# A change to a kernel

A Trainium2 kernel in Tile. Each change is traced through the code before it is run; then its result is given, and at the end why.

## The inputs

The reference program's inputs, by name, type and shape:

~~~text
L0_attn_x: float32 [4, 512, 256]
L0_attn_wq: float32 [2048, 256]
L0_attn_wk: float32 [512, 256]
L0_attn_wv: float32 [512, 256]
L0_attn_wo: float32 [256, 2048]
L0_attn_key_weights: float32 [16]
L0_ffn_router_w: float32 [256, 8]
L0_ffn_router_b: float32 [8]
L0_ffn_expert_w: float32 [8, 256, 256]
L0_ffn_expert_b: float32 [8, 256]
L0_ffn_proj_w: float32 [256, 256]
L0_ffn_proj_b: float32 [256]
L0_ffn_norm_w: float32 [256]
~~~

## The kernel

This version passes the check below.

~~~python
import math
from contextlib import ExitStack
import concourse.bass as bass
import concourse.tile as tile
from concourse import mybir
from concourse.masks import make_causal_mask, make_identity, make_upper_triangular
from concourse._compat import with_exitstack
F32 = mybir.dt.float32
I32 = mybir.dt.int32
AF = mybir.ActivationFunctionType
ALU = mybir.AluOpType
AX = mybir.AxisListType
P = 128
B = 4
S = 512
D = 256
H = 16
KV = 4
G = H // KV
HD = 128
E = 8
NC = D // P
NT = S // P
HALF = HD // 2
BL = 32
NB = P // BL
PARTS = ((0, 1), (2,), (3,))
GB = 2
NK = GB * NT
SLOTS = 2 * NK + E - 1
PAIRS = (SLOTS + 1) // 2
LN_EPS = 1e-5
RMS_EPS = 1e-6
LOWEST = -3.0e38
def macaron_kernel(outer: tile.TileContext, *args):
    outer.close()
    outer.compile()
    with tile.TileContext(outer.nc, schedule_with_timeline_sim=True) as tc:
        macaron(tc, *args)
@with_exitstack
def macaron(ctx: ExitStack, tc: tile.TileContext, x, wq, wk, wv, wo, key_weights, router_w, router_b,
                   expert_w, expert_b, proj_w, proj_b, norm_w, cos, sin, ramp, out):
    nc = tc.nc
    const = ctx.enter_context(tc.tile_pool(name="const", bufs=1))
    work = ctx.enter_context(tc.tile_pool(name="work", bufs=2))
    small = ctx.enter_context(tc.tile_pool(name="small", bufs=3))
    psum = ctx.enter_context(tc.tile_pool(name="psum", bufs=2, space=bass.MemoryType.PSUM))
    dram = ctx.enter_context(tc.tile_pool(name="dram", bufs=1, space=bass.MemoryType.DRAM))
    xs = [const.tile([P, NT, D], F32, tag=f"x{b}", name=f"x{b}") for b in range(B)]
    rw = const.tile([P, NC, E], F32, tag="rw", name="rw")
    rb = const.tile([P, E], F32, tag="rb", name="rb")
    rmp = const.tile([P, E], F32, tag="rmp", name="rmp")
    pw = const.tile([P, NC, D], F32, tag="pw", name="pw")
    pb = const.tile([P, D], F32, tag="pb", name="pb")
    nw = const.tile([P, D], F32, tag="nw", name="nw")
    wq_sb = const.tile([P, NC, H * HD], F32, tag="wq", name="wq_sb")
    wk_sb = const.tile([P, NC, KV * HD], F32, tag="wk", name="wk_sb")
    wv_sb = const.tile([P, NC, KV * HD], F32, tag="wv", name="wv_sb")
    wo_sb = const.tile([P, H, D], F32, tag="wo", name="wo_sb")
    kws = const.tile([P, H], F32, tag="kws", name="kws")
    cos_sb = const.tile([P, S], F32, tag="cos", name="cos_sb")
    sin_sb = const.tile([P, S], F32, tag="sin", name="sin_sb")
    def load_x(b):
        nc.sync.dma_start(xs[b], x[b * S : (b + 1) * S, :].rearrange("(t p) d -> p t d", p=P))
    load_x(0)
    nc.scalar.dma_start(rw, router_w.rearrange("(c p) e -> p c e", p=P))
    nc.scalar.dma_start(rb, router_b.partition_broadcast(P))
    nc.scalar.dma_start(rmp, ramp.partition_broadcast(P))
    places = [
        const.tile([P, NB * sum(t + 1 for t in ts), G * BL], F32, tag=f"turned{i}", name=f"turned{i}")
        for i, ts in enumerate(PARTS)
    ]
    def experts(who, bias_queue):
        room = [places[2][:, :8, :], places[2][:, 8:, :], places[0][:, :8, :], places[1][:, :8, :]]
        ews = [r.rearrange("p (e c h) x -> p e c (h x)", e=2, c=NC) for r in room]
        eb = work.tile([P, E, D], F32, tag="prT", name=f"eb_{who}")
        for j in range(4):
            for c in range(NC):
                e = 2 * j
                nc.sync.dma_start(
                    ews[j][:, :, c, :],
                    expert_w[e : e + 2, c * P : (c + 1) * P, :].rearrange("e p f -> p e f"),
                )
        bias_queue.dma_start(
            eb.rearrange("p e f -> p (e f)"), expert_b.rearrange("e f -> (e f)").partition_broadcast(P)
        )
        return ews, eb
    dense = {0: experts(0, nc.scalar)}
    nc.scalar.dma_start(pw, proj_w.rearrange("(c p) f -> p c f", p=P))
    nc.scalar.dma_start(pb, proj_b.partition_broadcast(P))
    nc.scalar.dma_start(nw, norm_w.partition_broadcast(P))
    for b in range(1, B):
        load_x(b)
    nc.sync.dma_start(wk_sb, wk.rearrange("(c p) n -> p c n", p=P))
    nc.sync.dma_start(wv_sb, wv.rearrange("(c p) n -> p c n", p=P))
    nc.sync.dma_start(cos_sb, cos)
    nc.sync.dma_start(sin_sb, sin)
    nc.sync.dma_start(kws, key_weights.partition_broadcast(P))
    nc.sync.dma_start(wq_sb, wq.rearrange("(c p) n -> p c n", p=P))
    nc.sync.dma_start(wo_sb, wo)
    wb = dram.tile([E, P, NC + 1, D], F32, tag="wb", name="wb")
    for i in range(E // 2):
        nc.sync.dma_start(
            wb[2 * i : 2 * i + 2, :, :NC, :].rearrange("e p c f -> p e (c f)"),
            dense[0][0][i].rearrange("p e c f -> p e (c f)"),
        )
    nc.sync.dma_start(wb[:, :, NC, :].rearrange("e p f -> p e f"), dense[0][1])
    ident = const.tile([P, P], F32, tag="ident", name="ident")
    make_identity(nc, ident)
    mask = const.tile([P, S], F32, tag="mask", name="mask")
    nc.gpsimd.memset(mask[:, : S - BL], 0.0)
    for a in range(NB):
        make_causal_mask(nc, mask[a * BL : (a + 1) * BL, S - BL :], mask_val=LOWEST)
    mhalf = const.tile([P, NT], F32, tag="mhalf", name="mhalf")
    nc.gpsimd.memset(mhalf, -0.5)
    before = const.tile([P, P], F32, tag="before", name="before")
    make_upper_triangular(nc, before, val=1.0, diag=False)
    ones = const.tile([P, P], F32, tag="ones", name="ones")
    nc.gpsimd.memset(ones, 1.0)
    tri = const.tile([P, E, E], F32, tag="tri", name="tri")
    nc.gpsimd.memset(tri, 1.0)
    nc.gpsimd.affine_select(
        out=tri, in_=tri, compare_op=ALU.is_gt, fill=0.0, base=0, pattern=[[1, E], [-1, E]], channel_multiplier=0
    )
    count = const.tile([P, P], F32, tag="count", name="count")
    nc.gpsimd.iota(count, pattern=[[1, P]], base=0, channel_multiplier=0, allow_small_or_imprecise_dtypes=True)
    tens = const.tile([P, NK], F32, tag="tens", name="tens")
    nc.gpsimd.iota(tens, pattern=[[P, NK]], base=0, channel_multiplier=0, allow_small_or_imprecise_dtypes=True)
    token = const.tile([P, NK], F32, tag="token", name="token")
    nc.gpsimd.iota(token, pattern=[[P, NK]], base=0, channel_multiplier=1, allow_small_or_imprecise_dtypes=True)
    nc.gpsimd.tensor_scalar_mul(nw, nw, 0.5)
    nc.gpsimd.tensor_scalar_mul(kws, kws, 1.0 / math.sqrt(HD))
    def layernorm(b, xn, who):
        mv = small.tile([P, NT, 2], F32, tag="mv", name=f"mv_{who}")
        rstd = small.tile([P, NT], F32, tag="rstd", name=f"rstd_{who}")
        for t in range(NT):
            st = small.tile([P, nc.vector.BN_STATS_DIM], F32, tag="st", name=f"st_{who}_{t}")
            nc.vector.bn_stats(st, xs[b][:, t, :])
            nc.vector.bn_aggr(mv[:, t, :], st)
        nc.gpsimd.tensor_scalar_add(rstd, mv[:, :, 1], LN_EPS)
        nc.gpsimd.tensor_tensor(rstd, rstd, mhalf, ALU.pow)
        yield
        for t in range(NT):
            nc.vector.tensor_scalar(
                xn[:, t, :], xs[b][:, t, :], mv[:, t, 0:1], rstd[:, t : t + 1], ALU.subtract, ALU.mult
            )
        yield
    def transposed(xn, xnT, who):
        for c in range(NC):
            pt = psum.tile([P, S], F32, tag="pt", name=f"ptx_{who}_{c}")
            for t in range(NT):
                nc.tensor.transpose(pt[:, t * P : (t + 1) * P], xn[:, t, c * P : (c + 1) * P], ident)
            nc.scalar.copy(xnT[c], pt)
    def ffn_route(f, b, group=None):
        who = f"f{f}_{b}"
        k = NT * (b - group.first) if group else 0
        if group:
            xn = work.tile([P, NT, D], F32, tag="xf", name=f"xn_{who}", bufs=1)
            xnT = [work.tile([P, 2, NC, P], F32, tag="xT", name=f"xnT_{who}_{c}") for c in range(NC)]
            xnT = [a.rearrange("p a c q -> p (a c q)") for a in xnT]
        else:
            both = work.tile([P, 2, NT * D], F32, tag="v", name=f"xn_{who}")
            xn = both[:, 0, :].rearrange("p (t d) -> p t d", d=D)
            xnT = [both[:, 1, c * S : (c + 1) * S] for c in range(NC)]
        yield from layernorm(b, xn, who)
        transposed(xn, xnT, who)
        if group:
            rows = slice(k * P, (k + NT) * P)
            nc.gpsimd.dma_start(group.xn[rows, :].rearrange("(t p) d -> p t d", p=P), xn)
        yield
        pl = psum.tile([P, NT, E], F32, tag="pj", name=f"pl_{who}")
        for t in range(NT):
            for c in range(NC):
                nc.tensor.matmul(
                    pl[:, t, :], xnT[c][:, t * P : (t + 1) * P], rw[:, c, :], start=(c == 0), stop=(c == NC - 1)
                )
        yield
        def st8(n):
            return small.tile([P, NT, E], F32, tag=n, name=f"{n}_{who}", bufs=1)
        def st1(n):
            return small.tile([P, NT], F32, tag=n, name=f"{n}_{who}", bufs=1)
        def wide(a):
            return a.unsqueeze(2).to_broadcast([P, NT, E])
        ramp_b = rmp.unsqueeze(1).to_broadcast([P, NT, E])
        def pick(values, n):
            top, last = st1(f"top{n}"), st1(f"last{n}")
            hit = group.hits[:, n - 1, k : k + NT, :] if group else st8(f"hit{n}")
            nc.vector.tensor_reduce(top, values, AX.X, ALU.max)
            nc.vector.tensor_tensor(hit, values, wide(top), ALU.is_equal)
            nc.vector.tensor_tensor(hit, hit, ramp_b, ALU.mult)
            nc.vector.tensor_reduce(last, hit, AX.X, ALU.max)
            nc.vector.tensor_tensor(hit, hit, wide(last), ALU.is_equal)
            return top, hit
        lg, rest = st8("lg"), st8("rest")
        nc.vector.tensor_tensor(lg, pl, rb.unsqueeze(1).to_broadcast([P, NT, E]), ALU.add)
        top1, hit1 = pick(lg, 1)
        nc.vector.scalar_tensor_tensor(rest, hit1, LOWEST, lg, ALU.mult, ALU.add)
        top2, hit2 = pick(rest, 2)
        e2, w1 = st1("e2"), st1("w1")
        nc.vector.tensor_tensor(e2, top2, top1, ALU.subtract)
        nc.scalar.activation(e2, e2, AF.Exp)
        for t in range(NT):
            nc.gpsimd.tensor_tensor(xn[:, t, :], xn[:, t, :], pb, ALU.add)
        yield
        nc.vector.tensor_scalar_add(w1, e2, 1.0)
        nc.vector.reciprocal(w1, w1)
        if group:
            nc.vector.tensor_scalar_mul(group.w[:, 0, k : k + NT], w1, 0.5)
            nc.vector.tensor_tensor(group.w[:, 1, k : k + NT], e2, group.w[:, 0, k : k + NT], ALU.mult)
            nc.vector.tensor_tensor(group.both[:, k : k + NT, :], hit1, hit2, ALU.add)
            for i in range(k, k + NT):
                nc.gpsimd.tensor_tensor(group.above[:, i + 1, :], group.above[:, i, :], group.both[:, i, :], ALU.add)
            nc.gpsimd.dma_start(group.res[rows, :].rearrange("(t p) d -> p t d", p=P), xn)
            return
        fw = st8("fw")
        nc.vector.tensor_tensor(e2, e2, w1, ALU.mult)
        nc.vector.tensor_tensor(hit1, hit1, wide(w1), ALU.mult)
        nc.vector.tensor_tensor(hit2, hit2, wide(e2), ALU.mult)
        nc.vector.tensor_tensor(fw, hit1, hit2, ALU.add)
        dense_routed[f, b] = xn, xnT, fw
    def ffn_experts(f, b, t, routed, weights):
        _, xnT, fw = routed
        ews, eb = weights
        who = f"f{f}_{b}_{t}"
        acc = work.tile([P, 2, D], F32, tag="ga", name=f"acc_{who}")[:, 0, :]
        for j in range(E // 2):
            ph = psum.tile([P, 2, D], F32, tag="sc", name=f"ph_{who}_{j}", bufs=3)
            for c in range(NC):
                nc.tensor.matmul(
                    ph, xnT[c][:, t * P : (t + 1) * P], ews[j][:, :, c, :],
                    start=(c == 0), stop=(c == NC - 1),
                )
            h = work.tile([P, 2, D], F32, tag="h", name=f"h_{who}_{j}")
            nc.vector.tensor_tensor(h, ph, eb[:, 2 * j : 2 * j + 2, :], ALU.add)
            s = work.tile([P, 2, D], F32, tag="tb", name=f"s_{who}_{j}", bufs=3)
            nc.scalar.activation(s, h, AF.Silu)
            for i in range(2):
                e = 2 * j + i
                if e == 0:
                    nc.vector.tensor_scalar_mul(acc, s[:, i, :], fw[:, t, 0:1])
                else:
                    nc.vector.scalar_tensor_tensor(acc, s[:, i, :], fw[:, t, e : e + 1], acc, ALU.mult, ALU.add)
        return acc
    class Group:
        def __init__(self, f, first):
            self.f, self.first = f, first
            self.xn = dram.tile([NK * P, D], F32, tag=f"xn{f}", name=f"xn_dram{f}")
            self.res = dram.tile([NK * P, D], F32, tag=f"res{f}", name=f"res{f}")
            self.rows = dram.tile([SLOTS * P, D], F32, tag=f"rows{f}", name=f"rows{f}")
            def kept(shape, n, dtype=F32):
                return small.tile(shape, dtype, tag=n, name=f"{n}_{f}", bufs=1)
            self.hits = kept([P, 2, NK, E], "hits")
            self.both = kept([P, NK, E], "both")
            self.above = kept([P, NK + 1, E], "above")
            self.w = kept([P, 2, NK], "w")
            self.slot = kept([P, 2, NK], "slot", I32)
            self.source = kept([P, SLOTS], "source", I32)
            self.expert = kept([1, SLOTS], "expert", I32)
            nc.gpsimd.memset(self.above[:, 0, :], 0.0)
    def ffn_slots(g):
        f = g.f
        def tmp(shape, n, dtype=F32):
            return small.tile(shape, dtype, tag=n, name=f"{n}_{f}", bufs=1)
        def wide(shape, n):
            return work.tile(shape, F32, tag="pr", name=f"{n}_{f}", bufs=5)
        rank = psum.tile([P, NK + 1, E], F32, tag="pj", name=f"rank_{f}")
        nc.tensor.matmul(rank[:, :NK, :], ones, g.above[:, :NK, :], start=True, stop=False)
        nc.tensor.matmul(rank[:, :NK, :], before, g.both, start=False, stop=True)
        nc.tensor.matmul(rank[:, NK, :], ones, g.above[:, NK, :], start=True, stop=True)
        yield
        more = wide([P, E, NK], "more")
        nc.vector.tensor_tensor(
            more, rank[:, NK, :].unsqueeze(2).to_broadcast([P, E, NK]),
            tens.unsqueeze(1).to_broadcast([P, E, NK]), ALU.is_gt,
        )
        tiles, base = tmp([P, E], "tiles"), tmp([P, E], "base")
        nc.vector.tensor_reduce(tiles, more, AX.X, ALU.add)
        sums = wide([P, E, E], "lower")
        nc.vector.tensor_tensor(sums, tiles.unsqueeze(1).to_broadcast([P, E, E]), tri, ALU.mult)
        nc.vector.tensor_reduce(base, sums, AX.X, ALU.add)
        pos = wide([P, NK, E], "pos")
        nc.vector.scalar_tensor_tensor(
            pos, base.unsqueeze(1).to_broadcast([P, NK, E]), float(P), rank[:, :NK, :], ALU.mult, ALU.add
        )
        sel = wide([P, 2, NK, E], "sel")
        for i in range(2):
            nc.vector.tensor_tensor(sel[:, i], g.hits[:, i], pos, ALU.mult)
        slot = tmp([P, 2, NK], "slotf")
        nc.vector.tensor_reduce(slot, sel, AX.X, ALU.add)
        nc.vector.tensor_copy(g.slot, slot)
        yield
        upto = wide([P, SLOTS, E], "upto")[0:1]
        nc.vector.tensor_tensor(
            upto, base[0:1, :].unsqueeze(1).to_broadcast([1, SLOTS, E]),
            count[0:1, :SLOTS].unsqueeze(2).to_broadcast([1, SLOTS, E]), ALU.is_le,
        )
        number = tmp([P, SLOTS], "number")[0:1]
        nc.vector.tensor_reduce(number, upto, AX.X, ALU.add)
        nc.vector.tensor_scalar_add(g.expert, number, -1.0)
        tile_i, place_i = tmp([P, 2, NK], "tilei", I32), tmp([P, 2, NK], "placei", I32)
        nc.vector.tensor_single_scalar(tile_i, g.slot, 7, ALU.logical_shift_right)
        nc.vector.tensor_single_scalar(place_i, g.slot, P - 1, ALU.bitwise_and)
        tile_f, place_f = tmp([P, 2, NK], "tilef"), tmp([P, 2, NK], "placef")
        nc.vector.tensor_copy(tile_f, tile_i)
        nc.vector.tensor_copy(place_f, place_i)
        yield
        source = psum.tile([P, SLOTS], F32, tag="pt", name=f"source_{f}")
        for i in range(2):
            inn = work.tile([P, NK, SLOTS], F32, tag="h", name=f"inn_{f}_{i}")
            nc.vector.tensor_tensor(
                inn, count[:, :SLOTS].unsqueeze(1).to_broadcast([P, NK, SLOTS]),
                tile_f[:, i, :].unsqueeze(2).to_broadcast([P, NK, SLOTS]), ALU.is_equal,
            )
            nc.vector.tensor_tensor(inn, inn, token.unsqueeze(2).to_broadcast([P, NK, SLOTS]), ALU.mult)
            for j in range(GB):
                at = work.tile([P, NT, P], F32, tag="pr", name=f"at_{f}_{i}_{j}", bufs=5)
                nc.vector.tensor_tensor(
                    at, count.unsqueeze(1).to_broadcast([P, NT, P]),
                    place_f[:, i, j * NT : (j + 1) * NT].unsqueeze(2).to_broadcast([P, NT, P]), ALU.is_equal,
                )
                for t in range(NT):
                    k = j * NT + t
                    nc.tensor.matmul(
                        source, at[:, t, :], inn[:, k, :], start=(i == 0 and k == 0), stop=(i == 1 and k == NK - 1)
                    )
                yield
        nc.vector.tensor_copy(g.source, source)
    def slots_pair(g, p):
        n = min(2, SLOTS - 2 * p)
        who = f"{g.f}_{p}"
        wts = []
        xg = work.tile([P, 2, D], F32, tag="xg", name=f"xg_{who}")
        for m in range(n):
            i = 2 * p + m
            e = nc.sync.value_load(g.expert[0:1, i : i + 1], min_val=0, max_val=E - 1)
            wt = work.tile([P, 1, NC + 1, D], F32, tag="wt", name=f"wt_{who}_{m}", bufs=4)
            nc.sync.dma_start(wt, wb[bass.DynSlice(e, 1)].rearrange("e p c f -> p e c f"))
            wts.append(wt)
            nc.gpsimd.indirect_dma_start(
                xg[:, m, :], None, g.xn[:, :], bass.IndirectOffsetOnAxis(ap=g.source[:, i : i + 1], axis=0)
            )
        yield
        yield
        pt = psum.tile([P, 2, NC, P], F32, tag="pt", name=f"ptg_{who}")
        for m in range(n):
            for c in range(NC):
                nc.tensor.transpose(pt[:, m, c, :], xg[:, m, c * P : (c + 1) * P], ident)
        xT = work.tile([P, 2, NC, P], F32, tag="xT", name=f"xT_{who}", bufs=2)
        nc.scalar.copy(xT[:, :n], pt[:, :n])
        yield
        ph = psum.tile([P, 2, D], F32, tag="pt", name=f"phg_{who}")
        h = work.tile([P, 2, D], F32, tag="h", name=f"hg_{who}")
        for m in range(n):
            for c in range(NC):
                nc.tensor.matmul(ph[:, m, :], xT[:, m, c, :], wts[m][:, 0, c, :], start=(c == 0), stop=(c == NC - 1))
        for m in range(n):
            nc.vector.tensor_tensor(h[:, m, :], ph[:, m, :], wts[m][:, 0, NC, :], ALU.add)
        s = work.tile([P, 2, D], F32, tag="tb", name=f"sg_{who}", bufs=3)
        nc.scalar.activation(s[:, :n], h[:, :n], AF.Tanh, scale=0.5)
        yield
        nc.vector.scalar_tensor_tensor(h[:, :n], s[:, :n], 1.0, h[:, :n], ALU.add, ALU.mult)
        yield
        nc.sync.dma_start(g.rows[2 * p * P : (2 * p + n) * P, :].rearrange("(m p) d -> p m d", p=P), h[:, :n])
    def combine(g, k):
        who = f"{g.f}_{k}"
        ga = work.tile([P, 2, D], F32, tag="ga", name=f"ga_{who}")
        for i in range(2):
            nc.gpsimd.indirect_dma_start(
                ga[:, i, :], None, g.rows[:, :], bass.IndirectOffsetOnAxis(ap=g.slot[:, i, k : k + 1], axis=0)
            )
        yield
        yield
        yield
        acc = ga[:, 0, :]
        nc.vector.tensor_scalar_mul(acc, acc, g.w[:, 0, k : k + 1])
        nc.vector.scalar_tensor_tensor(acc, ga[:, 1, :], g.w[:, 1, k : k + 1], acc, ALU.mult, ALU.add)
        res = work.tile([P, D], F32, tag="res", name=f"res_{who}")
        nc.gpsimd.dma_start(res, g.res[k * P : (k + 1) * P, :])
        yield
        yield from ffn_finish(g.f, g.first + k // NT, k % NT, res, acc)
    def ffn_finish(f, b, t, y, acc):
        who = f"f{f}_{b}_{t}"
        pt = psum.tile([P, NC, P], F32, tag="pt", name=f"ptc_{who}")
        for c in range(NC):
            nc.tensor.transpose(pt[:, c, :], acc[:, c * P : (c + 1) * P], ident)
        accT = work.tile([P, NC, P], F32, tag="accT", name=f"accT_{who}", bufs=1)
        nc.scalar.copy(accT, pt)
        yield
        po = psum.tile([P, D], F32, tag="pj", name=f"po_{who}")
        for c in range(NC):
            nc.tensor.matmul(po, accT[:, c, :], pw[:, c, :], start=(c == 0), stop=(c == NC - 1))
        nc.vector.tensor_tensor(y, po, y, ALU.add)
        yield
        sq = work.tile([P, 2 * D], F32, tag="h", name=f"sq_{who}")[:, :D]
        ms = small.tile([P, 1], F32, tag="ms", name=f"ms_{who}")
        nc.scalar.activation(sq, y, AF.Square, accum_out=ms)
        nc.gpsimd.tensor_scalar(ms, ms, 1.0 / D, RMS_EPS, ALU.mult, ALU.add)
        nc.gpsimd.tensor_tensor(ms, ms, mhalf[:, 0:1], ALU.pow)
        yield
        nc.vector.scalar_tensor_tensor(y, y, ms, nw, ALU.mult, ALU.mult)
        nc.gpsimd.tensor_tensor(xs[b][:, t, :], xs[b][:, t, :], y, ALU.add)
        if f == 1:
            r = b * S + t * P
            queue = nc.gpsimd if b < GB else nc.sync
            queue.dma_start(out[r : r + P, :], xs[b][:, t, :])
    def rope(dst, ps, who, scale=None):
        def blocks(a):
            return a.rearrange("p (k q) -> p k q", q=BL)
        tb = work.tile([P, S], F32, tag="tb", name=f"tb_{who}", bufs=3)
        lo, hi = slice(0, HALF), slice(HALF, HD)
        for o, i in ((lo, hi), (hi, lo)):
            if scale is None:
                nc.scalar.copy(tb[o, :], ps[i, :])
            else:
                nc.scalar.mul(tb[o, :], ps[i, :], scale[i, :])
        if scale is None:
            nc.vector.tensor_tensor(dst, blocks(ps), blocks(cos_sb), ALU.mult)
        else:
            nc.vector.scalar_tensor_tensor(dst, blocks(ps), scale, blocks(cos_sb), ALU.mult, ALU.mult)
        nc.vector.tensor_tensor(tb, tb, sin_sb, ALU.mult)
        nc.gpsimd.tensor_tensor(dst, dst, blocks(tb), ALU.subtract)
    def attn_prepare(b):
        who = f"a{b}"
        xn = work.tile([P, NT, D], F32, tag="xf", name=f"xn_{who}", bufs=1)
        yield from layernorm(b, xn, who)
        xnT = work.tile([P, NC, S], F32, tag="xnT", name=f"xnT_{who}")
        transposed(xn, [xnT[:, c, :] for c in range(NC)], who)
        yield
        v = work.tile([P, NT, KV * HD], F32, tag="v", name=f"v_{who}")
        for t in range(NT):
            pv = psum.tile([P, KV * HD], F32, tag="pj", name=f"pv_{who}_{t}")
            for c in range(NC):
                nc.tensor.matmul(
                    pv, xnT[:, c, t * P : (t + 1) * P], wv_sb[:, c, :], start=(c == 0), stop=(c == NC - 1)
                )
            nc.scalar.copy(v[:, t, :], pv)
            if t == 1:
                yield
        prep[b] = xnT, v
    def projected(xnT, w, h, who):
        ps = psum.tile([P, S], F32, tag="pj", name=f"pp_{who}")
        for c in range(NC):
            nc.tensor.matmul(
                ps, w[:, c, h * HD : (h + 1) * HD], xnT[:, c, :], start=(c == 0), stop=(c == NC - 1)
            )
        return ps
    def attn_k(b, kv, prep):
        kT = work.tile([P, S], F32, tag="kT", name=f"kT_{b}_{kv}")
        rope(kT.rearrange("p (k q) -> p k q", q=BL), projected(prep[0], wk_sb, kv, f"k_{b}_{kv}"), f"k_{b}_{kv}")
        return kT
    def attn_q(b, h, prep, qT):
        rope(qT[:, :, h % G, :], projected(prep[0], wq_sb, h, f"q_{b}_{h}"), f"q_{b}_{h}", kws[:, h : h + 1])
    def attn_scores(ts, part, qT, kT, who):
        turned = places[part]
        runs = NB * sum(t + 1 for t in ts)
        first = 0
        for t in ts:
            nm = small.tile([P, NB], F32, tag="nm", name=f"nm_{who}_{t}")
            sums = small.tile([P, NB], F32, tag="sums", name=f"sums_{who}_{t}")
            prs = []
            for r in range(NB):
                n = (NB * t + r + 1) * BL
                ps = psum.tile([P, S], F32, tag="sc", name=f"ps_{who}_{t}_{r}", bufs=3)
                nc.tensor.matmul(ps[:, :n], qT[:, NB * t + r, :, :], kT[:, :n], start=True, stop=True)
                nc.vector.tensor_tensor_reduce(
                    out=ps[:, :n], in0=ps[:, :n], in1=mask[:, S - n :], scale=-1.0, scalar=-LOWEST,
                    op0=ALU.add, op1=ALU.min, accum_out=nm[:, r : r + 1],
                )
                pr = work.tile([P, S], F32, tag="pr", name=f"pr_{who}_{t}_{r}", bufs=5)
                nc.scalar.activation(
                    pr[:, :n], ps[:, :n], AF.Exp, bias=nm[:, r : r + 1], scale=-1.0, accum_out=sums[:, r : r + 1]
                )
                prs.append((n, pr))
            nc.vector.reciprocal(sums, sums)
            for r, (n, pr) in enumerate(prs):
                nc.scalar.mul(pr[:, :n], pr[:, :n], sums[:, r : r + 1])
                nc.vector.transpose(
                    turned[:, first : first + n // BL, r * BL : (r + 1) * BL],
                    pr[:, :n].rearrange("p (k i) -> p k i", i=BL),
                )
            first += NB * (t + 1)
        prT = work.tile([P, NB, NT * G * BL], F32, tag="prT", name=f"prT_{who}")
        for g in range(NB):
            for c in range(NB):
                nc.sync.dma_start(
                    prT[c * BL : (c + 1) * BL, g, : runs * BL].rearrange("p (j x) -> p j x", x=G * BL),
                    turned[g * BL : (g + 1) * BL, c:runs:NB, :],
                )
        return prT
    def attn_values(b, kv, ts, prT, v):
        oTs = []
        first = 0
        for t in ts:
            who = f"{b}_{kv}_{t}"
            po = psum.tile([P, G, P], F32, tag="po", name=f"pa_{who}", bufs=1)
            for j in range(t + 1):
                nc.tensor.matmul(
                    po, v[:, j, kv * HD : (kv + 1) * HD], prT[:, :, (first + j) * P : (first + j + 1) * P],
                    start=(j == 0), stop=(j == t),
                )
            first += t + 1
            oT = work.tile([P, G, P], F32, tag="oT", name=f"oT_{who}")
            nc.scalar.copy(oT, po)
            oTs.append((b, kv, t, oT))
        return oTs
    def attn_out(b, kv, t, oT):
        pw_ = psum.tile([P, D], F32, tag="pt", name=f"pw_{b}_{kv}_{t}")
        for i in range(G):
            nc.tensor.matmul(
                pw_, oT[:, i, :], wo_sb[:, kv * G + i, :], start=(i == 0), stop=(i == G - 1)
            )
        nc.vector.tensor_tensor(xs[b][:, t, :], pw_, xs[b][:, t, :], ALU.add)
    def at_once(steps):
        for _ in steps:
            pass
    def ffn_dense(f, b, weights, ahead=None):
        routed = dense_routed.pop((f, b))
        late = None
        for t in range(NT):
            acc = ffn_experts(f, b, t, routed, weights)
            if late is not None:
                at_once(ffn_finish(f, b, t - 1, routed[0][:, t - 1, :], late))
            late = acc
            if t == 1 and ahead is not None:
                at_once(ahead)
        at_once(ffn_finish(f, b, NT - 1, routed[0][:, NT - 1, :], late))
    NU = KV * len(PARTS)
    groups = [(b, kv) for b in range(B) for kv in range(KV)]
    units = [(g, ts) for g in range(len(groups)) for ts in PARTS]
    prep, kTs, qTs = {}, {}, {}
    def project(g, heads):
        if g >= len(groups):
            return
        b, kv = groups[g]
        for i in heads:
            if i == 0:
                kTs[g] = attn_k(b, kv, prep[b])
                qTs[g] = work.tile([P, S // BL, G, BL], F32, tag="qT", name=f"qT_{b}_{kv}")
            attn_q(b, kv * G + i, prep[b], qTs[g])
    prTs = {}
    def score(n):
        if n < len(units):
            g, ts = units[n]
            who = "_".join(str(i) for i in (*groups[g], ts[0]))
            prTs[n] = attn_scores(ts, PARTS.index(ts), qTs[g], kTs[g], who)
    dense_routed = {}
    at_once(ffn_route(0, 0))
    ffn_dense(0, 0, dense[0], ffn_route(0, 1))
    ffn_dense(0, 1, dense[0], attn_prepare(0))
    for turned, ts in zip(places, PARTS):
        first = 0
        for t in ts:
            for c in range(1, NB):
                nc.gpsimd.memset(turned[:, first + NB * t + c, : c * BL], 0.0)
            first += NB * (t + 1)
    project(0, range(G))
    score(0)
    project(1, (0, 1))
    score(1)
    PLACES = 4
    begin = {}
    def at(place, steps):
        begin.setdefault(place, []).append(steps)
    def routed_ffn(f, first, routes, slots):
        def route(b):
            if f not in gs:
                gs[f] = Group(f, first)
            yield from ffn_route(f, b, gs[f])
        def later(steps, *args):
            yield from steps(gs[f], *args)
        for b, place in zip((first, first + 1), routes):
            at(place, route(b))
        at(slots, later(ffn_slots))
        place = slots + 8
        for p in range(PAIRS):
            at(place + 2 * p, later(slots_pair, p))
        place += 2 * PAIRS + 5
        for k in range(NK):
            at(place + 3 * k, later(combine, k))
    gs = {}
    L = PLACES * NU
    routed_ffn(0, 2, (0, 4), 10)
    routed_ffn(1, 0, (L + 20, 2 * L + 6), 2 * L + 14)
    for b in range(1, B):
        at(b * L - 28, attn_prepare(b))
    at(3 * L + 32, ffn_route(1, 2))
    running = []
    def place(i):
        running.extend(begin.get(i, ()))
        for steps in list(running):
            if next(steps, "done") == "done":
                running.remove(steps)
    waiting = []
    for n, (g, ts) in enumerate(units):
        b, kv = groups[g]
        place(PLACES * n)
        part = PARTS.index(ts)
        project(g + (1 if part == 0 else 2), ((2, 3), (0,), (1,))[part])
        place(PLACES * n + 1)
        score(n + 2)
        place(PLACES * n + 2)
        for w in waiting:
            attn_out(*w)
        place(PLACES * n + 3)
        waiting = attn_values(b, kv, ts, prTs.pop(n), prep[b][1])
    dense[1] = experts(1, nc.sync)
    for w in waiting:
        attn_out(*w)
    ffn_dense(1, B - 2, dense[1], ffn_route(1, B - 1))
    ffn_dense(1, B - 1, dense[1])
def kernel(**inputs):
    import numpy as np
    import concourse.bacc as bacc
    from concourse.bass_utils import run_bass_kernel_spmd
    def given(name):
        return np.asarray(inputs["L0_" + name])
    def rows(a):
        return np.ascontiguousarray(a.T)
    inv_freq = np.float32(1.0) / np.power(np.float32(10000.0), np.arange(HALF, dtype=np.float32) / np.float32(HALF))
    ang = inv_freq[:, None] * np.arange(S, dtype=np.float32)[None, :]
    cos, sin = np.cos(ang), np.sin(ang)
    arrays = {
        "x": np.ascontiguousarray(given("attn_x").reshape(B * S, D)),
        "wq": rows(given("attn_wq")),
        "wk": rows(given("attn_wk")),
        "wv": rows(given("attn_wv")),
        "wo": np.ascontiguousarray(given("attn_wo").T.reshape(H, HD, D).transpose(1, 0, 2)),
        "key_weights": given("attn_key_weights"),
        "router_w": given("ffn_router_w"),
        "router_b": given("ffn_router_b"),
        "expert_w": given("ffn_expert_w"),
        "expert_b": given("ffn_expert_b"),
        "proj_w": given("ffn_proj_w"),
        "proj_b": given("ffn_proj_b"),
        "norm_w": given("ffn_norm_w"),
        "cos": np.concatenate([cos, cos]).astype(np.float32),
        "sin": np.concatenate([sin, -sin]).astype(np.float32),
        "ramp": np.arange(E, 0, -1).astype(np.float32),
    }
    nc = bacc.Bacc("TRN2", target_bir_lowering=False, num_devices=1)
    args = [
        nc.dram_tensor(f"in_{name}_dram", a.shape, mybir.dt.from_np(a.dtype), kind="ExternalInput").ap()
        for name, a in arrays.items()
    ]
    out = nc.dram_tensor("out_0_dram", (B * S, D), F32, kind="ExternalOutput").ap()
    with tile.TileContext(nc) as tc:
        macaron_kernel(tc, *args, out)
    r = run_bass_kernel_spmd(nc, [{f"in_{name}_dram": a for name, a in arrays.items()}], core_ids=[0])
    return r.results[0]["out_0_dram"].reshape(B, S, D)
~~~

## The check

Each version is built for the chip and then run in the instruction-level simulator with its race detector on. The run must end, and the outputs must be finite and agree with the reference within bounds. A version can fail by a data race, a semaphore race, a deadlock, NaN or inf, wrong values, a read of memory that it has not written, or a refusal by the build. The simulator fills memory that was never written with NaN and refuses most reads of bytes that still belong to an earlier tile. Tile gives a tile its slot at its first write; tiles of one tag take their slots in the order in which the code first writes them, while other ready work may be reordered; a deadlock over slots is found when the kernel is built.

## Change 1, to the kernel above

~~~diff
--- before.py
+++ after.py
@@ -25,10 +25,8 @@
 BL = 32
 NB = P // BL
 PARTS = ((0, 1), (2,), (3,))
-GB = 2
-NK = GB * NT
-SLOTS = 2 * NK + E - 1
-PAIRS = (SLOTS + 1) // 2
+MAXB = 3
+MAXK = MAXB * NT
 LN_EPS = 1e-5
 RMS_EPS = 1e-6
 LOWEST = -3.0e38
@@ -124,10 +122,10 @@
     )
     count = const.tile([P, P], F32, tag="count", name="count")
     nc.gpsimd.iota(count, pattern=[[1, P]], base=0, channel_multiplier=0, allow_small_or_imprecise_dtypes=True)
-    tens = const.tile([P, NK], F32, tag="tens", name="tens")
-    nc.gpsimd.iota(tens, pattern=[[P, NK]], base=0, channel_multiplier=0, allow_small_or_imprecise_dtypes=True)
-    token = const.tile([P, NK], F32, tag="token", name="token")
-    nc.gpsimd.iota(token, pattern=[[P, NK]], base=0, channel_multiplier=1, allow_small_or_imprecise_dtypes=True)
+    tens = const.tile([P, MAXK], F32, tag="tens", name="tens")
+    nc.gpsimd.iota(tens, pattern=[[P, MAXK]], base=0, channel_multiplier=0, allow_small_or_imprecise_dtypes=True)
+    token = const.tile([P, MAXK], F32, tag="token", name="token")
+    nc.gpsimd.iota(token, pattern=[[P, MAXK]], base=0, channel_multiplier=1, allow_small_or_imprecise_dtypes=True)
     nc.gpsimd.tensor_scalar_mul(nw, nw, 0.5)
     nc.gpsimd.tensor_scalar_mul(kws, kws, 1.0 / math.sqrt(HD))
     def layernorm(b, xn, who):
@@ -222,7 +220,8 @@
         _, xnT, fw = routed
         ews, eb = weights
         who = f"f{f}_{b}_{t}"
-        acc = work.tile([P, 2, D], F32, tag="ga", name=f"acc_{who}")[:, 0, :]
+        ga = work.tile([P, 2, D], F32, tag="ga", name=f"acc_{who}")
+        acc = ga[:, 0, :]
         for j in range(E // 2):
             ph = psum.tile([P, 2, D], F32, tag="sc", name=f"ph_{who}_{j}", bufs=3)
             for c in range(NC):
@@ -240,25 +239,32 @@
                     nc.vector.tensor_scalar_mul(acc, s[:, i, :], fw[:, t, 0:1])
                 else:
                     nc.vector.scalar_tensor_tensor(acc, s[:, i, :], fw[:, t, e : e + 1], acc, ALU.mult, ALU.add)
-        return acc
+        return ga
     class Group:
-        def __init__(self, f, first):
-            self.f, self.first = f, first
-            self.xn = dram.tile([NK * P, D], F32, tag=f"xn{f}", name=f"xn_dram{f}")
-            self.res = dram.tile([NK * P, D], F32, tag=f"res{f}", name=f"res{f}")
-            self.rows = dram.tile([SLOTS * P, D], F32, tag=f"rows{f}", name=f"rows{f}")
-            def kept(shape, n, dtype=F32):
-                return small.tile(shape, dtype, tag=n, name=f"{n}_{f}", bufs=1)
-            self.hits = kept([P, 2, NK, E], "hits")
-            self.both = kept([P, NK, E], "both")
-            self.above = kept([P, NK + 1, E], "above")
-            self.w = kept([P, 2, NK], "w")
-            self.slot = kept([P, 2, NK], "slot", I32)
-            self.source = kept([P, SLOTS], "source", I32)
-            self.expert = kept([1, SLOTS], "expert", I32)
+        def __init__(self, f, first, nb):
+            self.f, self.first, self.nb = f, first, nb
+            self.who = f"{f}_{first}"
+            self.nk = nk = nb * NT
+            self.slots = slots = 2 * nk + E - 1
+            self.pairs = (slots + 1) // 2
+            self.xn = dram.tile([nk * P, D], F32, tag=f"xn{self.who}", name=f"xn_dram{self.who}")
+            self.res = dram.tile([nk * P, D], F32, tag=f"res{self.who}", name=f"res{self.who}")
+            self.rows = dram.tile([slots * P, D], F32, tag=f"rows{self.who}", name=f"rows{self.who}")
+            own, room = ("1", NT) if nb == 1 else ("", MAXK)
+            def kept(shape, n, used, dtype=F32):
+                a = small.tile(shape, dtype, tag=n + own, name=f"{n}_{self.who}", bufs=1)
+                return a[used]
+            al = slice(None)
+            self.hits = kept([P, 2, room, E], "hits", (al, al, slice(nk)))
+            self.both = kept([P, room, E], "both", (al, slice(nk)))
+            self.above = kept([P, room + 1, E], "above", (al, slice(nk + 1)))
+            self.w = kept([P, 2, room], "w", (al, al, slice(nk)))
+            self.slot = kept([P, 2, room], "slot", (al, al, slice(nk)), I32)
+            self.source = kept([P, 2 * room + E - 1], "source", (al, slice(slots)), I32)
+            self.expert = kept([1, 2 * room + E - 1], "expert", (al, slice(slots)), I32)
             nc.gpsimd.memset(self.above[:, 0, :], 0.0)
     def ffn_slots(g):
-        f = g.f
+        f, NK, SLOTS = g.who, g.nk, g.slots
         def tmp(shape, n, dtype=F32):
             return small.tile(shape, dtype, tag=n, name=f"{n}_{f}", bufs=1)
         def wide(shape, n):
@@ -271,7 +277,7 @@
         more = wide([P, E, NK], "more")
         nc.vector.tensor_tensor(
             more, rank[:, NK, :].unsqueeze(2).to_broadcast([P, E, NK]),
-            tens.unsqueeze(1).to_broadcast([P, E, NK]), ALU.is_gt,
+            tens[:, :NK].unsqueeze(1).to_broadcast([P, E, NK]), ALU.is_gt,
         )
         tiles, base = tmp([P, E], "tiles"), tmp([P, E], "base")
         nc.vector.tensor_reduce(tiles, more, AX.X, ALU.add)
@@ -285,7 +291,7 @@
         sel = wide([P, 2, NK, E], "sel")
         for i in range(2):
             nc.vector.tensor_tensor(sel[:, i], g.hits[:, i], pos, ALU.mult)
-        slot = tmp([P, 2, NK], "slotf")
+        slot = tmp([P, 2, MAXK], "slotf")[:, :, :NK]
         nc.vector.tensor_reduce(slot, sel, AX.X, ALU.add)
         nc.vector.tensor_copy(g.slot, slot)
         yield
@@ -294,13 +300,13 @@
             upto, base[0:1, :].unsqueeze(1).to_broadcast([1, SLOTS, E]),
             count[0:1, :SLOTS].unsqueeze(2).to_broadcast([1, SLOTS, E]), ALU.is_le,
         )
-        number = tmp([P, SLOTS], "number")[0:1]
+        number = tmp([P, 2 * MAXK + E - 1], "number")[0:1, :SLOTS]
         nc.vector.tensor_reduce(number, upto, AX.X, ALU.add)
         nc.vector.tensor_scalar_add(g.expert, number, -1.0)
-        tile_i, place_i = tmp([P, 2, NK], "tilei", I32), tmp([P, 2, NK], "placei", I32)
+        tile_i, place_i = (tmp([P, 2, MAXK], n, I32)[:, :, :NK] for n in ("tilei", "placei"))
         nc.vector.tensor_single_scalar(tile_i, g.slot, 7, ALU.logical_shift_right)
         nc.vector.tensor_single_scalar(place_i, g.slot, P - 1, ALU.bitwise_and)
-        tile_f, place_f = tmp([P, 2, NK], "tilef"), tmp([P, 2, NK], "placef")
+        tile_f, place_f = (tmp([P, 2, MAXK], n)[:, :, :NK] for n in ("tilef", "placef"))
         nc.vector.tensor_copy(tile_f, tile_i)
         nc.vector.tensor_copy(place_f, place_i)
         yield
@@ -311,8 +317,8 @@
                 inn, count[:, :SLOTS].unsqueeze(1).to_broadcast([P, NK, SLOTS]),
                 tile_f[:, i, :].unsqueeze(2).to_broadcast([P, NK, SLOTS]), ALU.is_equal,
             )
-            nc.vector.tensor_tensor(inn, inn, token.unsqueeze(2).to_broadcast([P, NK, SLOTS]), ALU.mult)
-            for j in range(GB):
+            nc.vector.tensor_tensor(inn, inn, token[:, :NK].unsqueeze(2).to_broadcast([P, NK, SLOTS]), ALU.mult)
+            for j in range(g.nb):
                 at = work.tile([P, NT, P], F32, tag="pr", name=f"at_{f}_{i}_{j}", bufs=5)
                 nc.vector.tensor_tensor(
                     at, count.unsqueeze(1).to_broadcast([P, NT, P]),
@@ -326,8 +332,8 @@
                 yield
         nc.vector.tensor_copy(g.source, source)
     def slots_pair(g, p):
-        n = min(2, SLOTS - 2 * p)
-        who = f"{g.f}_{p}"
+        n = min(2, g.slots - 2 * p)
+        who = f"{g.who}_{p}"
         wts = []
         xg = work.tile([P, 2, D], F32, tag="xg", name=f"xg_{who}")
         for m in range(n):
@@ -362,7 +368,7 @@
         yield
         nc.sync.dma_start(g.rows[2 * p * P : (2 * p + n) * P, :].rearrange("(m p) d -> p m d", p=P), h[:, :n])
     def combine(g, k):
-        who = f"{g.f}_{k}"
+        who = f"{g.who}_{k}"
         ga = work.tile([P, 2, D], F32, tag="ga", name=f"ga_{who}")
         for i in range(2):
             nc.gpsimd.indirect_dma_start(
@@ -377,13 +383,13 @@
         res = work.tile([P, D], F32, tag="res", name=f"res_{who}")
         nc.gpsimd.dma_start(res, g.res[k * P : (k + 1) * P, :])
         yield
-        yield from ffn_finish(g.f, g.first + k // NT, k % NT, res, acc)
-    def ffn_finish(f, b, t, y, acc):
+        yield from ffn_finish(g.f, g.first + k // NT, k % NT, res, ga)
+    def ffn_finish(f, b, t, y, ga):
         who = f"f{f}_{b}_{t}"
         pt = psum.tile([P, NC, P], F32, tag="pt", name=f"ptc_{who}")
         for c in range(NC):
-            nc.tensor.transpose(pt[:, c, :], acc[:, c * P : (c + 1) * P], ident)
-        accT = work.tile([P, NC, P], F32, tag="accT", name=f"accT_{who}", bufs=1)
+            nc.tensor.transpose(pt[:, c, :], ga[:, 0, c * P : (c + 1) * P], ident)
+        accT = ga[:, 1, :].rearrange("p (c q) -> p c q", c=NC)
         nc.scalar.copy(accT, pt)
         yield
         po = psum.tile([P, D], F32, tag="pj", name=f"po_{who}")
@@ -401,7 +407,7 @@
         nc.gpsimd.tensor_tensor(xs[b][:, t, :], xs[b][:, t, :], y, ALU.add)
         if f == 1:
             r = b * S + t * P
-            queue = nc.gpsimd if b < GB else nc.sync
+            queue = nc.gpsimd if b < B - 1 else nc.sync
             queue.dma_start(out[r : r + P, :], xs[b][:, t, :])
     def rope(dst, ps, who, scale=None):
         def blocks(a):
@@ -513,16 +519,15 @@
     def at_once(steps):
         for _ in steps:
             pass
-    def ffn_dense(f, b, weights, ahead=None):
+    def ffn_dense(f, b, weights, between):
         routed = dense_routed.pop((f, b))
         late = None
         for t in range(NT):
-            acc = ffn_experts(f, b, t, routed, weights)
+            ga = ffn_experts(f, b, t, routed, weights)
             if late is not None:
                 at_once(ffn_finish(f, b, t - 1, routed[0][:, t - 1, :], late))
-            late = acc
-            if t == 1 and ahead is not None:
-                at_once(ahead)
+            late = ga
+            between(t)
         at_once(ffn_finish(f, b, NT - 1, routed[0][:, NT - 1, :], late))
     NU = KV * len(PARTS)
     groups = [(b, kv) for b in range(B) for kv in range(KV)]
@@ -543,53 +548,78 @@
             g, ts = units[n]
             who = "_".join(str(i) for i in (*groups[g], ts[0]))
             prTs[n] = attn_scores(ts, PARTS.index(ts), qTs[g], kTs[g], who)
+    PLACES = 4
+    L = PLACES * NU
+    begin, running, done = {}, [], set()
+    def at(place, steps):
+        begin.setdefault(place, []).append(steps)
+    def place(i):
+        running.extend(begin.pop(i, ()))
+        for steps in list(running):
+            if next(steps, "done") == "done":
+                running.remove(steps)
+    def until(needed, steps, *args):
+        while not done.issuperset(needed):
+            yield
+        yield from steps(*args)
+    def marked(name, steps, *args):
+        yield from steps(*args)
+        done.add(name)
+    def routed_rows(g, apart, apart2):
+        for p in range(g.pairs):
+            running.append(marked(("pair", g.who, p), slots_pair, g, p))
+            for _ in range(apart):
+                yield
+        while not done.issuperset(("pair", g.who, p) for p in range(g.pairs)):
+            yield
+        for k in range(g.nk):
+            running.append(marked(("tile", g.f, g.first + k // NT, k % NT), combine, g, k))
+            for _ in range(apart2):
+                yield
+    def routed_ffn(f, first, routes, slots, apart, apart2):
+        group = []
+        nb = len(routes)
+        def route(b):
+            if not group:
+                group.append(Group(f, first, nb))
+            yield from ffn_route(f, b, group[0])
+        def of(steps, *args):
+            yield from steps(group[0], *args)
+        bs = range(first, first + nb)
+        for b, p in zip(bs, routes):
+            at(p, until([("attention", b)] if f else [], marked, ("route", f, b), route, b))
+        at(slots, until([("route", f, b) for b in bs], marked, ("slots", f, first), of, ffn_slots))
+        at(slots, until([("slots", f, first)], of, routed_rows, apart, apart2))
+    def rows_of(b):
+        return [("tile", 0, b, t) for t in range(NT)]
     dense_routed = {}
     at_once(ffn_route(0, 0))
-    ffn_dense(0, 0, dense[0], ffn_route(0, 1))
-    ffn_dense(0, 1, dense[0], attn_prepare(0))
+    one = Group(0, 1, 1)
+    ffn_dense(0, 0, dense[0], lambda t: at_once(ffn_route(0, 1, one)) if t == 1 else None)
+    at_once(attn_prepare(0))
     for turned, ts in zip(places, PARTS):
         first = 0
         for t in ts:
             for c in range(1, NB):
                 nc.gpsimd.memset(turned[:, first + NB * t + c, : c * BL], 0.0)
             first += NB * (t + 1)
+    at(-6, routed_rows(one, 1, 1))
+    at_once(ffn_slots(one))
     project(0, range(G))
+    place(-6)
     score(0)
-    project(1, (0, 1))
+    place(-5)
+    project(1, (0,))
+    place(-4)
+    project(1, (1,))
+    place(-3)
     score(1)
-    PLACES = 4
-    begin = {}
-    def at(place, steps):
-        begin.setdefault(place, []).append(steps)
-    def routed_ffn(f, first, routes, slots):
-        def route(b):
-            if f not in gs:
-                gs[f] = Group(f, first)
-            yield from ffn_route(f, b, gs[f])
-        def later(steps, *args):
-            yield from steps(gs[f], *args)
-        for b, place in zip((first, first + 1), routes):
-            at(place, route(b))
-        at(slots, later(ffn_slots))
-        place = slots + 8
-        for p in range(PAIRS):
-            at(place + 2 * p, later(slots_pair, p))
-        place += 2 * PAIRS + 5
-        for k in range(NK):
-            at(place + 3 * k, later(combine, k))
-    gs = {}
-    L = PLACES * NU
-    routed_ffn(0, 2, (0, 4), 10)
-    routed_ffn(1, 0, (L + 20, 2 * L + 6), 2 * L + 14)
+    place(-2)
+    place(-1)
+    routed_ffn(0, 2, (8, 12), 18, 2, 2)
+    routed_ffn(1, 0, (L + 32, 2 * L + 6, 3 * L + 6), 3 * L + 8, 1, 1)
     for b in range(1, B):
-        at(b * L - 28, attn_prepare(b))
-    at(3 * L + 32, ffn_route(1, 2))
-    running = []
-    def place(i):
-        running.extend(begin.get(i, ()))
-        for steps in list(running):
-            if next(steps, "done") == "done":
-                running.remove(steps)
+        at(b * L - 28, until(rows_of(b), attn_prepare, b))
     waiting = []
     for n, (g, ts) in enumerate(units):
         b, kv = groups[g]
@@ -601,13 +631,19 @@
         place(PLACES * n + 2)
         for w in waiting:
             attn_out(*w)
+        if n % NU == 0:
+            done.add(("attention", b - 1))
         place(PLACES * n + 3)
         waiting = attn_values(b, kv, ts, prTs.pop(n), prep[b][1])
     dense[1] = experts(1, nc.sync)
     for w in waiting:
         attn_out(*w)
-    ffn_dense(1, B - 2, dense[1], ffn_route(1, B - 1))
-    ffn_dense(1, B - 1, dense[1])
+    at_once(ffn_route(1, B - 1))
+    ffn_dense(1, B - 1, dense[1], lambda t: [place(B * L + 4 * t + i) for i in range(4)])
+    i = B * L + 4 * NT
+    while running:
+        place(i)
+        i += 1
 def kernel(**inputs):
     import numpy as np
     import concourse.bacc as bacc
~~~

### Trace

1. Hunks in order.
- GB, NK, SLOTS, PAIRS give way to MAXB=3, MAXK=12; `tens`, `token` become [P,12].
- `ffn_experts` returns the whole `ga` tile.
- `Group` takes nb: nk 4, 8, 12; slots 15, 23, 31; pairs 8, 12, 16. Kept tags get suffix "1" for nb=1, otherwise shared tags of room 12, bufs=1.
- `ffn_slots`: per-group sizes, sliced temporaries; `rank`, `more`, `pos`, `sel`, `upto`, `inn`, `source` change shape.
- `slots_pair`, `combine`: names, `g.slots`.
- `ffn_finish`: `accT` is now `ga[:, 1, :]`; output queue by `b < B - 1`.
- Schedule: groups (0,1), (0,2-3), (1,0-2); `until`/`marked`; places -6..-1; tail places from 192, then `while running`.

2. Shapes at NK=12, SLOTS=31. `rank` is 13×8×4 = 416 B, inside one bank. `inn` is 12×31×4 = 1488 B, below the 2048 B of tag "h". `sel` is 768 B and `upto` 992 B, below the 2048 B of "pr". Largest token is 11×128+127 = 1535, `xn` has 1536 rows. Largest slot is below 31×128 = rows of `g.rows`. Tiles needed: 24 full plus at most 7 partial = 31. SBUF: "accT" (1 KiB) is gone, the new small tags add some hundreds of bytes. No PSUM tag is added.

3. `accT` aliasing. In `combine`, `scalar_tensor_tensor(acc, ga[:, 1, :], ...)` reads half 1 before `nc.scalar.copy(accT, pt)` writes it, on the same tile, so Tile tracks it. Layout: 256 = 2×128, matching `pt` [P,NC,P]. In dense use half 1 is written by the copy before the `po` matmul reads it. The cost: `ga` now lives until the `po` matmul.

4. Sliced operands. `tensor_reduce(slot, sel, ...)` writes a [P,2,NK] view with a row step of 12; `g.hits[:, i]` is [P,nk,E]. These views are written over `:NK` and read over `:NK` only. `g.source[:, i:i+1]` with i < slots is covered by `tensor_copy(g.source, source)`. `above[:,0]` is memset, `above[:, i+1]` is written for i < nk.

5. Group `one`, prologue. The route is traced at t=1 of dense(0,0). Its `xn` takes "xf", its two `xnT` both "xT" slots; all are released after the router matmuls and the `res` DMA. Dense routed data lives in "v", slot 1; `v_a0` takes slot 2. `eb` holds one "prT" until dense(0,0) ends, before score(0). `ffn_slots(one)` is traced before `place(-6)`, so `g.expert` and `g.source` exist. The weights come from `wb`, written before the memsets of `places`.

6. Timing. L=48. Appending to `running` during `place` takes effect at the next place. `slots_pair` takes 6 steps, `combine` 8 (four yields, three in `ffn_finish`, final). Group `one`: pair p appended at -6+p, runs -5+p..p; the last is done at 7. Combines run from about 9..16 to 12..19. `attn_prepare(1)` at place 20 waits on `rows_of(1)`, satisfied; it ends at 24, and project(4) is needed at n=7? For n=7: g=2, part 1, project(4,(0,)) at place 28 reads `prep[1]`. Present.

7. Group (0,2): routes at 8 and 12, six steps each, done by 17; slots 18..25; pairs every 2 to about 53; combines every 2, done about 76; b=2 rows done about 68. `attn_prepare(2)` starts about 68-69 and ends by 74; project(8) is at n=19, place 76. Present. b=3 is at 116, ample.

8. Slot pressure with `apart=1`, "wt" bufs=4. Pair p, with a its first place: a loads wt×2 and xg; a+2 transposes; a+3 matmuls and bias add release wt. Pair p+2 loads its wt at a+2 and needs pair p's slots, released by instructions traced at a+3. Those depend on xT of pair p (a+2, traced before pair p+2 in `running` order), a "pt" slot and an "h" slot. Does anything they need sit behind the stalled wt? "xg" bufs=2: pair p+2's gather needs pair p's transposes, traced earlier. At a+3, `ph` of p needs "pt"; earlier "pt" tiles have earlier readers. `h` of p is written at a+3 and released by the DMA at a+5 on sync. `h` of p needs the slot of `h` of p-2, released by its DMA at a+3, traced first, on the sync queue. The wt loads of p+2 were traced on sync at a+2 but have no slot, so Tile may schedule the ready DMA ahead of them. Work of different tags can be reordered; no same-tag cycle: wt(p+2) ← ph/h(p) ← h(p-2) store ← work of p-2 only.

9. "h" is shared. `sq` of combines and `inn` are short-lived. In the tail the dense `h` tiles interleave with the `sq` tiles of combines. Group (1,0): route b=2 at 150 (attention 2 is marked at n=36, place 146) ends 155; slots about 156..165; pairs run about 167..187; combines run 188..195 up to 199..206, so pairs end before the dense tail.

10. "ga" bufs=2 with `apart2=1`. Combine k writes ga at c+k, and releases it at the `po` matmul at c+k+5. So ga(k+2) waits on po(k), which needs `res`(k) only for the following add. "res" bufs=2: res(k+2) waits on step 8 of k. Chains of k depend on k-2 alone. "pt": written at step 5, copied at once. "pj": `po` read at once by an add needing res(k).

11. Cross-tag cycle with attention? `po`(k) follows earlier "pj" tiles, of which those of attention are consumed at once. `pt`(k) stalls on ga(k), later "pt" writes (`attn_out`) queue behind it. ga(k) needs po(k-2), traced at c+k+3, before pt(k) at c+k+4. No cycle.

12. Tail, dense interleaved. Tag order of "ga": combines 0-3 written at about 188..191 (k=0 first write near 188-189), then dense acc(t=0), traced whole before place 192. acc0 needs the slot of ga(k-1 of the last written), say ga2, released by po(2), traced near place 195-196. In the trace after acc0's first write come the remaining j iterations: "h", "tb", "sc" tiles. With acc0 blocked, `s` j=0..2 hold all three "tb" slots unreleased; `h` j=3 is written and waits for a "tb" slot, holding one "h" slot. Combines 0..3 then need: ga2 waits ga0 (po0: pt, pj only); ga3 waits ga1. po(2) needs pt(2), after pt(1); "pj" po(2) needs po(0) released by its add, res(0) available. po(2) matmul releases ga2, so acc0 proceeds.

13. Continuing: places 192..195 write ga4..7 after acc0. acc0 is held until finish(t=0), traced after `ffn_experts` t=1. One slot remains: ga4, 5, 6, 7 pass through it, then acc1. ga7 must release through po(7), traced at about place 200, after t=1 and finish(0). finish(0)'s `pt` is traced before place 196, so precedes pt(7) (about 199) in tag order; it needs only acc0 and can run, releasing acc0. Then acc1 gets a slot once ga7 has been written; ga7 can take acc0's. ga5 needs ga4 or acc0 released, and finish(0) needs only earlier "pt"/"pj" of combines up to about k=3. Free. Next: acc1, ga8..11, acc2; finish(1) precedes pt of k≥8, follows pt 4..7. acc1 and ga8 could hold both slots only after ga7 is written; each ga4..7 written releases through own pt in order; finish(0)'s add needs no "res". `sq` of finish(0) needs "h", after h of t=1, which may hold only one slot (j=3). `sq`(k) follow; res releases follow. But "h" order: blocked t=1 keeps j=3 written, so order advances. Resolves.

14. Forecast. Sizes, slices and data order close. The riskiest part is "ga" with two slots shared by twelve combines and the dense tail; it resolves because finish(t-1) needs only earlier-traced tiles and the three "tb" slots let `h` advance. The places were counted approximately, so a slot deadlock at build remains the leading danger, but none was found; a pass is forecast.

Verdict before the run: it passes the check (chance of passing: 57 in 100).

### Result

The version deadlocked.

~~~text
DeadlockException: Deadlock detected!
Tile above_1_0_4274 (needed by I-4279, InstMemset from kernel.py::265) is waiting for a slot of tag 'above' of pool 'small' (bufs=1); all of that tag's slots are held by above_0_2_1457.
Tile w_0_1_282 (needed by I-449, InstTensorScalarPtr from kernel.py::206) is waiting for a slot of tag 'w1' of pool 'small' (bufs=1); all of that tag's slots are held by w1_f0_1_440.
Tile res_0_1_2_1753 (needed by I-1754, InstDMACopy from kernel.py::384) is waiting for a slot of tag 'res' of pool 'work' (bufs=2); all of that tag's slots are held by res_0_1_0_1627, res_0_1_1_1689.
Tile ga_0_1_2_1585 (needed by I-1588, InstDMACopy from kernel.py::374) is waiting for a slot of tag 'ga' of pool 'work' (bufs=2); all of that tag's slots are held by ga_0_1_0_1495, ga_0_1_1_1563.
Tile e2_f0_2_1617 (needed by I-1619, InstTensorTensor from kernel.py::198) is waiting for a slot of tag 'e2' of pool 'small' (bufs=1); all of that tag's slots are held by e2_f0_1_439.
Tile oT_0_1_1_1807 (needed by I-1808, InstTensorCopy from kernel.py::509) is waiting for a slot of tag 'oT' of pool 'work' (bufs=2); all of that tag's slots are held by oT_0_0_3_1597, oT_0_1_0_1802.
Tile pa_0_1_2_2011 (needed by I-2012, InstMatmult from kernel.py::503) is waiting for a slot of tag 'po' of pool 'psum' (bufs=1); all of that tag's slots are held by pa_0_1_1_1804.
Tile ps_0_2_2_2_3_2087 (needed by I-2088, InstMatmult from kernel.py::470) is waiting for a slot of tag 'sc' of pool 'psum' (bufs=3); all of that tag's slots are held by ps_0_2_2_2_0_2072, ps_0_2_2_2_1_2077, ps_0_2_2_2_2_2082.
Tile prT_0_2_0_1953 (needed by I-1954, InstDMACopy from kernel.py::491) is waiting for a slot of tag 'prT' of pool 'work' (bufs=2); all of that tag's slots are held by prT_0_1_2_1533, prT_0_1_3_1726.
If the tiles on a line above must be live at the same time, raise bufs= for their tag or give some of them another tag.
  line 683, in kernel: macaron_kernel(tc, *args, out)
[cut]
~~~

## Trying a fix

The second line of the message is the root: `w_0_1_282` waits for tag 'w1', whose one slot `w1_f0_1_440` holds. The change's `kept` forms `tag=n + own`; with nb=1, `own` is "1", so "w" becomes "w1". `ffn_route` already uses that tag for `st1("w1")`, also in `small` with bufs=1. The temporary is written first, and its last reader, `tensor_scalar_mul(group.w[:, 0, k : k + NT], w1, 0.5)`, is also the first write of `group.w`. Each waits for the other. The e2, ga and res lines name work that depends on `group.w`; the remaining printed lines are likely its backlog. The message is cut. The two tiles are live together and need a higher `bufs=` or different tags. A distinct suffix cures this at its source; "hits1", "both1", "above1", "slot1", "source1" and "expert1" match no other tag.

~~~diff
--- before.py
+++ after.py
@@ -251,5 +251,5 @@
             self.res = dram.tile([nk * P, D], F32, tag=f"res{self.who}", name=f"res{self.who}")
             self.rows = dram.tile([slots * P, D], F32, tag=f"rows{self.who}", name=f"rows{self.who}")
-            own, room = ("1", NT) if nb == 1 else ("", MAXK)
+            own, room = ("_one", NT) if nb == 1 else ("", MAXK)
             def kept(shape, n, used, dtype=F32):
                 a = small.tile(shape, dtype, tag=n + own, name=f"{n}_{self.who}", bufs=1)
~~~

With "w_one" the write of `group.w` no longer waits for the slot of its own operand, so `e2`, `w1` and the combines can proceed. The new tag costs 2 × 4 × 4 = 32 bytes per partition. The first fault stopped the schedule early, so a later slot cycle may still show, above all among `ga`, `h` and `pj` in the dense tail. Recounting that tail finds each needed `po` traced early enough, which favours a pass. Chance of passing: 72 in 100.

The patched version passed the check.

The pass bears out the tag clash; the forecast's later slot cycle did not show, and the patched version was not run on a chip. The patch cures the fault: only the suffix changes, no order is added, and group `one` keeps its own tiles beside those of the larger groups. It gives up only 32 bytes per partition. None of the six other suffixed tags needs mending.

## Why change 1 failed

The rule that decides the case comes from the check's own text and the code: a tile takes its slot at its first write, so where one instruction reads one tile and first writes another, the two cannot share a tag with one slot. Before the change, `kept` used the plain tag "w", which kept `group.w` apart from `st1("w1")`.

On a chip. The build stops while the instructions are being ordered, so no program exists and nothing reaches a chip.

The trace in hindsight. Step 1 noted "Kept tags get suffix "1" for nb=1", but no step formed the seven resulting tags and compared them with the other tags of `small`. Step 2 counts them as "the new small tags", which is false for "w1". Step 5 visited the route of group `one`, and of its tags looked only at those of pool `work`. Writing out "w" + "1" beside `st1("w1")` would have shown the clash, which deadlocks on every schedule.

The counts in steps 9, 12 and 13 are slightly off. `ffn_slots` starts in the place where the route ends and runs 155..164. The pairs end at 185, the combines run 187..194 up to 198..205, and five `ga` tiles precede the dense tail, not four. Places 192..195 therefore write ga5..8, not ga4..7 as step 13 has it. Only ga9..11 follow acc1, and the `pt` of k=8, traced at place 199, comes before that of finish(1), not after it. Step 2 reaches the right bound of 31 tiles, but not by "24 full plus at most 7 partial": 24 full tiles would leave no rows over, and the worst case is 23 full and 8 partial.

Step 14 forecast a pass and ranked "ga" as the riskiest part; the slot deadlock that it did not find lay in the tag "w1". The patched version keeps the two-slot "ga" scheme of steps 10 to 13 and passes the check.

To carry over. When a change builds pool tags by joining strings, write out every resulting tag and compare it with the existing tags of that pool. For any match, check whether the tiles that hold all of the tag's slots can be released without the first write of the tile that waits. With bufs=1, one instruction that reads one tile and first writes the other is the plainest case where they cannot.
